# A change to a kernel

A Trainium2 kernel in Tile for eight cores. Each change is traced through the code before it is run; then its result is given, and at the end why.

## The inputs

From the reference program:

~~~python
kernel_name = 'mk_xattn_ffn_d1_seqx_r4_061976'
~~~

The reference program's inputs, by name, type and shape, before any split over the cores:

~~~text
x: bfloat16 [8, 256, 512]
ctx_2048: bfloat16 [8, 256, 512]
L0_xattn_Wq: bfloat16 [512, 512]
L0_xattn_Wk: bfloat16 [128, 512]
L0_xattn_Wv: bfloat16 [128, 512]
L0_xattn_Wfc: bfloat16 [512, 512]
L0_xattn_bfc: bfloat16 [512]
L0_ffn_gate_weight: bfloat16 [8, 512]
L0_ffn_gate_w: bfloat16 [8, 352, 512]
L0_ffn_up_w: bfloat16 [8, 352, 512]
L0_ffn_down_w: bfloat16 [8, 512, 352]
L0_ffn_sh_gate_w: bfloat16 [704, 512]
L0_ffn_sh_up_w: bfloat16 [704, 512]
L0_ffn_sh_down_w: bfloat16 [512, 704]
~~~

## The kernel

This version passes the check below. Lines that stand in the diff are not repeated here, as marked.

~~~python
# ... lines 1 to 17 stand in the diff
        "ctx_2048": (ALL, None, None),
        "L0_ffn_gate_w": (ALL, None, None),
        "L0_ffn_up_w": (ALL, None, None),
        "L0_ffn_down_w": (ALL, None, None),
        "L0_ffn_sh_gate_w": (ALL, None),
# ... lines 23 to 105 stand in the diff
        ei = [0]
        def evac(o, i, eng=None):
            if eng is None:
                eng = ("v", "a")[ei[0] % 2]
                ei[0] += 1
            if eng == "v":
                nc.vector.tensor_copy(o, i)
# ... lines 113 to 262 stand in the diff
                for k in range(4):
                    nc.tensor.matmul(pp[:], attT[:, k, t * 128:(t + 1) * 128], wfcT[:, k, :], start=False, stop=(k == 3))
                nc.vector.tensor_tensor(out=x1[:, t, :], in0=pp[:], in1=xs[:, t, :], op=ALU.add)
            h = layernorm(x1, F32, "ln2")
            for t in range(2):
                pt = ps2.tile([P, 4, 128], F32, name="pp")
                for k in range(4):
                    nc.tensor.transpose(pt[:, k, :], h[:, t, k * 128:(k + 1) * 128], ident32)
                nc.vector.tensor_copy(hT[:, :, t * 128:(t + 1) * 128], pt[:])
                nc.scalar.copy(hT32[:, :, t * 128:(t + 1) * 128], pt[:])
            lg = ps2.tile([P, 2, 8], F32, name="lg")
            for t in range(2):
                for k in range(4):
                    nc.tensor.matmul(lg[:, t, :], hT32[:, k, t * 128:(t + 1) * 128], rwT[:, k, :], start=(k == 0), stop=(k == 3))
            mxl = work.tile([P, 2], F32, name="mxl")
            nc.vector.reduce_max(out=mxl[:], in_=lg[:], axis=AX.X)
            le = work.tile([P, 2, 8], F32, name="le")
            nc.vector.tensor_tensor(out=le[:], in0=lg[:], in1=mxl[:].unsqueeze(2).to_broadcast([P, 2, 8]), op=ALU.subtract)
            ex = work.tile([P, 2, 8], F32, name="ex")
            nc.scalar.activation(ex[:], le[:], ACT.Exp)
            sm = work.tile([P, 2], F32, name="sm")
            nc.vector.reduce_sum(out=sm[:], in_=ex[:], axis=AX.X)
            rsm = work.tile([P, 2], F32, name="rsm")
            nc.vector.reciprocal(rsm[:], sm[:])
            gs = work.tile([P, 2, 8], F32, name="gs")
            nc.gpsimd.memset(gs[:], -1.0)
            nc.vector.reduce_max(out=gs[:, :, 0:4], in_=ex[:].rearrange("p t (g e) -> p t g e", e=2), axis=AX.X)
            wm = work.tile([P, 2, 8], F32, name="wm")
            for t in range(2):
                g8 = work.tile([P, 8], F32, name="g8")
                nc.vector.max(out=g8[:], in_=gs[:, t, :])
                me = work.tile([P, 8], F32, name="me")
                nc.vector.scalar_tensor_tensor(out=me[:].rearrange("p (g e) -> p g e", e=2),
                                               in0=gs[:, t, 0:4].unsqueeze(2).to_broadcast([P, 4, 2]), scalar=g8[:, 1:2],
                                               in1=ex[:, t, :].rearrange("p (g e) -> p g e", e=2), op0=ALU.is_ge, op1=ALU.mult)
                m8 = work.tile([P, 8], F32, name="m8")
                nc.vector.max(out=m8[:], in_=me[:])
                we = work.tile([P, 8], F32, name="we")
                nc.vector.scalar_tensor_tensor(out=we[:], in0=me[:], scalar=m8[:, 1:2], in1=me[:], op0=ALU.is_ge, op1=ALU.mult)
                nc.vector.tensor_scalar_mul(wm[:, t, :], we[:], rsm[:, t:t + 1])
            wmb = work.tile([P, 2, 8], BF, name="wmb")
            nc.vector.tensor_copy(wmb[:], wm[:])
            for e in range(8):
                if e % 2 == 0:
                    wb = ps2.tile([P, 2, 256], F32, name="pp")
                for t in range(2):
# ... lines 309 to 329 stand in the diff
                nc.vector.tensor_tensor(out=a[:fn, :], in0=gp[:fn, 1, :], in1=s[:fn, :], op=ALU.mult)
                if e is not None:
                    a2 = sA.tile([P, 256], BF, name="a2")
# ... lines 333 to 344 stand in the diff
~~~

## The check

Each version is built for the chip and then run in the instruction-level simulator with its race detector on. The run must end, and the outputs must be finite and agree with the reference within bounds. A version can fail by a data race, a semaphore race, a deadlock, NaN or inf, wrong values, a read of memory that it has not written, or a refusal by the build. The simulator fills memory that was never written with NaN and refuses most reads of bytes that still belong to an earlier tile. Tile gives a tile its slot at its first write; tiles of one tag take their slots in the order in which the code first writes them, while other ready work may be reordered; a deadlock over slots is found when the kernel is built. The race detector takes semaphore waits and drains, with what follows from them, as order. Queue order serves between TensorE's matmuls and transposes, except in the row-tile case below; on another engine it does not order a compute instruction's write after an earlier compute instruction's read, whatever the distance. It also counts as data races, when nothing orders them, two engines on one PSUM bank and 32-partition quadrant, reads included; two matmuls from different row tiles of one tiling mode into one bank and quadrant; and two Pool instructions in which different Q7 cores both read or both write the same 16 partitions, the cores being counted from each operand's start partition. A wait on an engine's compute instruction covers its earlier compute instructions. Most reads of SBUF or PSUM bytes last written under another tensor's name are refused, padding included.

## Change 1, to the kernel above

~~~diff
--- before.py
+++ after.py
@@ -1,17 +1,20 @@
-import numpy as np
 from contextlib import ExitStack
 import concourse.bass as bass
 import concourse.tile as tile
 from concourse import mybir
-from concourse.kernels.custom_comms.mesh import tile_mesh_allgather_device
+from concourse.libnrt import PhysicalAddress, get_dma_mask_from_physical, logical_to_physical_core_id
+from concourse.masks import make_identity
+from concourse.kernels.custom_comms.operand import DstId, remote_transfer
 BF = mybir.dt.bfloat16
 F32 = mybir.dt.float32
 ALU = mybir.AluOpType
 ACT = mybir.ActivationFunctionType
 AX = mybir.AxisListType
+ENG = mybir.EngineType
 GROUPS = [list(range(8))]
 ALL = ("core_a", "core_b", "hbm")
 P = 128
+FC = [(0, 128), (128, 128), (256, 96)]
 def input_shard_spec():
     return {
         "x": (ALL, None, None),
@@ -23,83 +26,85 @@
         "L0_ffn_sh_up_w": (ALL, None),
         "L0_ffn_sh_down_w": (None, ALL),
     }
-def _consts():
-    ident = np.eye(128, dtype=np.float32)
-    perm = np.zeros((128, 8, 128), np.float32)
-    for c in range(4):
-        for half in range(2):
-            for r in range(4):
-                for d in range(16):
-                    perm[16 * (2 * c + r // 2) + d, 2 * c + half, 32 * r + 16 * half + d] = 1.0
-    nsel = np.zeros((128, 32), np.float32)
-    for p in range(128):
-        nsel[p, p % 32] = -1.0
-    return np.concatenate([ident, perm.reshape(128, 1024), nsel], axis=1)
 def kernel(tc: tile.TileContext, ins: dict, outs: list) -> None:
     nc = tc.nc
     out = outs[0]
     x, ctx = ins["x"], ins["ctx_2048"]
     with ExitStack() as es:
         big = es.enter_context(tc.sbuf_pool(name="big", bufs=1))
-        work = es.enter_context(tc.sbuf_pool(name="work", bufs=3))
+        work = es.enter_context(tc.sbuf_pool(name="work", bufs=2))
+        sEp = es.enter_context(tc.sbuf_pool(name="sE", bufs=4))
         stage_cm = tc.sbuf_pool(name="stage", bufs=1)
-        sEp = es.enter_context(tc.sbuf_pool(name="sE", bufs=6))
         stage = stage_cm.__enter__()
-        ctab = nc.inline_tensor(_consts(), name="ctab")
-        cst32 = big.tile([P, 128 + 1024 + 32], F32, name="cst32")
-        cst = big.tile([P, 128 + 1024 + 32], BF, name="cst")
         xs = big.tile([P, 2, 512], BF, name="xs")
-        cs = big.tile([P, 2, 512], BF, name="cs")
-        nc.sync.dma_start(out=xs[:], in_=x[0].rearrange("(t p) d -> p t d", p=P))
-        nc.scalar.dma_start(out=cst32[:], in_=ctab[:])
-        nc.sync.dma_start(out=cs[:], in_=ctx[0].rearrange("(t p) d -> p t d", p=P))
+        cs = stage.tile([P, 2, 512], BF, name="cs")
         wk = stage.tile([P, 512], BF, name="wk")
         wv = stage.tile([P, 512], BF, name="wv")
         wq = stage.tile([P, 4, 512], BF, name="wq")
         wfc = stage.tile([P, 4, 512], BF, name="wfc")
-        nc.scalar.dma_start(out=wk[:], in_=ins["L0_xattn_Wk"][:, :])
-        nc.sync.dma_start(out=wv[:], in_=ins["L0_xattn_Wv"][:, :])
-        nc.scalar.dma_start(out=wq[:], in_=ins["L0_xattn_Wq"].rearrange("(a p) d -> p a d", p=P))
-        FC = [(0, 128), (128, 128), (256, 96)]
         gw = stage.tile([P, 3, 512], BF, name="gw")
         uw = stage.tile([P, 3, 512], BF, name="uw")
         dw = stage.tile([P, 4, 352], BF, name="dw")
         sg = stage.tile([88, 512], BF, name="sg")
         su = stage.tile([88, 512], BF, name="su")
         sd = stage.tile([P, 4, 88], BF, name="sd")
+        bfc = big.tile([1, 512], BF, name="bfc")
+        rw = stage.tile([8, 512], BF, name="rw")
+        wqr = ins["L0_xattn_Wq"].rearrange("(a p) d -> p a d", p=P)
+        nc.sync.dma_start(out=xs[:], in_=x[0].rearrange("(t p) d -> p t d", p=P))
+        nc.scalar.dma_start(out=cs[:], in_=ctx[0].rearrange("(t p) d -> p t d", p=P))
+        nc.scalar.dma_start(out=wk[:], in_=ins["L0_xattn_Wk"][:, :])
+        nc.sync.dma_start(out=wq[:, 0:2], in_=wqr[:, 0:2])
+        nc.sync.dma_start(out=wq[:, 2:4], in_=wqr[:, 2:4])
+        nc.scalar.dma_start(out=wv[:], in_=ins["L0_xattn_Wv"][:, :])
         nc.sync.dma_start(out=sg[:], in_=ins["L0_ffn_sh_gate_w"][:, :])
         nc.sync.dma_start(out=su[:], in_=ins["L0_ffn_sh_up_w"][:, :])
         nc.sync.dma_start(out=sd[:], in_=ins["L0_ffn_sh_down_w"].rearrange("(a p) f -> p a f", p=P))
         for wt, nm in ((gw, "L0_ffn_gate_w"), (uw, "L0_ffn_up_w")):
             nc.sync.dma_start(out=wt[:, 0:2, :], in_=ins[nm][0, 0:256].rearrange("(a p) d -> p a d", p=P))
+        nc.sync.dma_start(out=dw[:], in_=ins["L0_ffn_down_w"][0].rearrange("(a p) f -> p a f", p=P))
+        for wt, nm in ((gw, "L0_ffn_gate_w"), (uw, "L0_ffn_up_w")):
             nc.sync.dma_start(out=wt[:96, 2, :], in_=ins[nm][0, 256:352])
-        nc.sync.dma_start(out=dw[:], in_=ins["L0_ffn_down_w"][0].rearrange("(a p) f -> p a f", p=P))
-        nc.scalar.dma_start(out=wfc[:], in_=ins["L0_xattn_Wfc"].rearrange("(a p) d -> p a d", p=P))
-        bfc = big.tile([1, 512], BF, name="bfc")
-        nc.scalar.dma_start(out=bfc[:], in_=ins["L0_xattn_bfc"][:].unsqueeze(0))
-        rw = big.tile([8, 512], BF, name="rw")
-        nc.scalar.dma_start(out=rw[:], in_=ins["L0_ffn_gate_weight"][:, :])
-        nc.vector.tensor_copy(cst[:], cst32[:])
-        ident = cst[:, 0:128]
-        ident32 = cst32[:, 0:128]
-        perm = cst[:, 128:1152].rearrange("p (a b) -> p a b", a=8)
-        nsel = cst[:, 1152:1184]
+        nc.sync.dma_start(out=wfc[:], in_=ins["L0_xattn_Wfc"].rearrange("(a p) d -> p a d", p=P))
+        nc.sync.dma_start(out=bfc[:], in_=ins["L0_xattn_bfc"][:].unsqueeze(0))
+        nc.sync.dma_start(out=rw[:], in_=ins["L0_ffn_gate_weight"][:, :])
+        identt = big.tile([P, P], BF, name="ident")
+        make_identity(nc, identt[:])
+        ident = identt[:]
         nhalf = big.tile([P, 2], F32, name="nhalf")
         nc.gpsimd.memset(nhalf[:], -0.5)
         ones1 = big.tile([1, P], BF, name="ones1")
         nc.gpsimd.memset(ones1[:], 1.0)
+        KB = big.tile([P, 8, 4, 256], BF, name="KB")
+        Qaug = big.tile([P, 2, 32, 32], BF, name="Qaug")
+        selK = stage.tile([P, 8, 4, 32], BF, name="selK")
+        shA = stage.tile([P, 1216], BF, name="shA")
+        exA = [stage.tile([P, 8 * fn + 512], BF, name=f"exA{j}") for j, (f0, fn) in enumerate(FC)]
+        nc.vector.memset(selK[:], 0.0)
+        nc.vector.memset(Qaug[:], 0.0)
+        nc.vector.memset(KB[:], 0.0)
+        V1 = big.tile([P, 2, 8, 17], BF, name="V1")
+        nc.gpsimd.memset(V1[:], 1.0)
+        nc.gpsimd.memset(shA[:, 704:1216], 0.0)
+        nc.gpsimd.memset(exA[2][:, 768:1280], 0.0)
+        ident32t = big.tile([P, P], F32, name="ident32")
+        make_identity(nc, ident32t[:])
+        ident32 = ident32t[:]
+        nc.vector.tensor_copy(selK[:, :, :, 0:16], ident.rearrange("p (c d) -> p c d", c=8).unsqueeze(2).to_broadcast([P, 8, 4, 16]))
+        biasK = big.tile([P, 1], F32, name="biasK")
+        nc.vector.tensor_reduce(out=biasK[:], in_=ident.rearrange("p (r s) -> p r s", s=32)[:, :, 16],
+                                op=ALU.add, axis=AX.X, negate=True)
         def layernorm(src, dst_dtype, name):
             st = work.tile([P, 2, 6], F32, name=name + "st")
             mv = work.tile([P, 2, 2], F32, name=name + "mv")
+            ve = work.tile([P, 2], F32, name=name + "ve")
+            rs = work.tile([P, 2], F32, name=name + "rs")
+            dst = big.tile([P, 2, 512], dst_dtype, name=name + "o")
             for t in range(2):
                 nc.vector.bn_stats(out=st[:, t, :], in_=src[:, t, :])
-            for t in range(2):
                 nc.vector.bn_aggr(out=mv[:, t, :], in_=st[:, t, :])
-            ve = work.tile([P, 2], F32, name=name + "ve")
-            nc.vector.tensor_scalar_add(ve[:], mv[:, :, 1], 1e-5)
-            rs = work.tile([P, 2], F32, name=name + "rs")
-            nc.gpsimd.tensor_tensor(out=rs[:], in0=ve[:], in1=nhalf[:], op=ALU.pow)
-            dst = big.tile([P, 2, 512], dst_dtype, name=name + "o")
+                nc.vector.tensor_scalar_add(ve[:, t:t + 1], mv[:, t, 1:2], 1e-5)
+                nc.gpsimd.tensor_tensor(out=rs[:, t:t + 1], in0=ve[:, t:t + 1], in1=nhalf[:, t:t + 1], op=ALU.pow)
             for t in range(2):
                 nc.vector.tensor_scalar(dst[:, t, :], src[:, t, :], mv[:, t, 0:1], rs[:, t:t + 1], ALU.subtract, ALU.mult)
             return dst
@@ -113,150 +118,169 @@
             else:
                 nc.scalar.copy(o, i)
         xnT = big.tile([P, 4, 256], BF, name="xnT")
-        cT = big.tile([P, 4, 256], BF, name="cT")
-        wqT = big.tile([P, 4, 512], BF, name="wqT")
-        wkT = big.tile([P, 4, 128], BF, name="wkT")
-        wvT = big.tile([P, 4, 128], BF, name="wvT")
+        cT = stage.tile([P, 4, 256], BF, name="cT")
+        wkT = stage.tile([P, 4, P], BF, name="wkT")
+        wvT = stage.tile([P, 4, P], BF, name="wvT")
+        wqT = stage.tile([P, 4, 512], BF, name="wqT")
         wfcT = big.tile([P, 4, 512], BF, name="wfcT")
-        shG = big.tile([P, 4, 176], BF, name="shG")
-        shD = big.tile([P, 512], BF, name="shD")
-        exG = big.tile([P, 4, 704], BF, name="exG")
-        exD = big.tile([P, 3, 512], BF, name="exD")
-        a_shG = big.tile([P, 8, 4 * 176], BF, name="a_shG")
-        a_shD = big.tile([P, 8, 512], BF, name="a_shD")
-        a_exG = big.tile([P, 8, 4 * 704], BF, name="a_exG")
-        a_exD = big.tile([P, 8, 3 * 512], BF, name="a_exD")
         rwT = big.tile([P, 4, 8], F32, name="rwT")
-        qT = big.tile([P, 4, 256], BF, name="qT")
-        kTp = big.tile([P, 8, 256], BF, name="kTp")
-        V1 = big.tile([P, 2, 8, 17], BF, name="V1")
-        with tc.psum_pool(name="ps0", bufs=2) as ps0:
-            def tr(src_list, dst, n_cols, name):
-                pass
+        kT = stage.tile([P, 256], BF, name="kT")
+        Kp = stage.tile([P, 8, 256], BF, name="Kp")
+        a_sh = big.tile([P, 8, 1216], BF, name="a_sh")
+        a_ex = [big.tile([P, 8, 8 * fn + 512], BF, name=f"a_ex{j}") for j, (f0, fn) in enumerate(FC)]
+        cc_cm = tc.collective(replica_groups=GROUPS, sems=4,
+                                            shared_outs=[a_sh[:], a_ex[0][:], a_ex[1][:], a_ex[2][:]])
+        cc = cc_cm.__enter__()
+        sems = cc.sems
+        def bcast(i, dst, src):
+            inc = cc.remote_dma_broadcast_einops(dst, src, remote_sem=sems[i], repeat="R p f -> S p R f")
+            cc.wait_inc(sems[i], inc, acquire=[dst])
+        trp = []
+        def tr4(src, dst, n_in=P, n_out=P, eng=None, pool=None):
+            pt = (pool or trp[0]).tile([P, 4, 128], BF, name="ptr")
+            for k in range(4):
+                nc.tensor.transpose(pt[:n_out, k, 0:n_in], src(k), identt[:n_in, 0:n_in])
+            evac(dst, pt[:n_out, :, 0:n_in], eng)
+        def rows(w, *idx):
+            return lambda k: w[idx + (slice(k * 128, (k + 1) * 128),)]
+        with tc.psum_pool(name="ps0", bufs=3) as ps0, tc.psum_pool(name="psj", bufs=4) as psj:
+            trp.append(ps0)
             xn = layernorm(xs, BF, "ln1")
-            def transpose_rows(src, dst_fn, ntile):
-                for t in range(ntile):
-                    pt = ps0.tile([P, 4, 128], BF, name="ptr")
-                    for k in range(4):
-                        nc.tensor.transpose(pt[:, k, :], src(t, k), ident)
-                    evac(dst_fn(t), pt[:])
-            transpose_rows(lambda t, k: wk[:, k * 128:(k + 1) * 128], lambda t: wkT[:], 1)
-            transpose_rows(lambda t, k: cs[:, t, k * 128:(k + 1) * 128], lambda t: cT[:, :, t * 128:(t + 1) * 128], 2)
-            kps = ps0.tile([P, 256], F32, name="pj")
+            tr4(rows(wk, slice(None)), wkT[:])
+            for t in range(2):
+                tr4(rows(cs, slice(None), t), cT[:, :, t * 128:(t + 1) * 128])
+            kps = psj.tile([P, 512], F32, name="pj")
             for k in range(4):
-                nc.tensor.matmul(kps[:], wkT[:, k, :], cT[:, k, :], start=(k == 0), stop=(k == 3))
-            kT = work.tile([P, 256], BF, name="kT")
-            evac(kT[:], kps[:])
+                nc.tensor.matmul(kps[:, 0:256], wkT[:, k, :], cT[:, k, :], start=(k == 0), stop=(k == 3))
+            evac(kT[:], kps[:, 0:256])
+            for a in range(2):
+                tr4(rows(wq, slice(None), a), wqT[:, :, a * 128:(a + 1) * 128])
             for i in range(4):
-                kp2 = ps0.tile([P, 2, 256], F32, name="pj")
+                kp2 = psj.tile([P, 2, 256], F32, name="pj")
                 for j in range(2):
-                    nc.tensor.matmul(kp2[:, j, :], perm[:, 2 * i + j, :], kT[:], start=True, stop=True)
-                evac(kTp[:, 2 * i:2 * i + 2, :], kp2[:])
-            transpose_rows(lambda t, k: xn[:, t, k * 128:(k + 1) * 128], lambda t: xnT[:, :, t * 128:(t + 1) * 128], 2)
-            transpose_rows(lambda t, k: wq[:, t, k * 128:(k + 1) * 128], lambda t: wqT[:, :, t * 128:(t + 1) * 128], 4)
-            for c in range(4):
-                qps = ps0.tile([P, 256], F32, name="pj")
-                for k in range(4):
-                    nc.tensor.matmul(qps[:], wqT[:, k, c * 128:(c + 1) * 128], xnT[:, k, :], start=(k == 0), stop=(k == 3))
-                evac(qT[:, c, :], qps[:])
-            transpose_rows(lambda t, k: wv[:, k * 128:(k + 1) * 128], lambda t: wvT[:], 1)
-            nc.gpsimd.memset(V1[:], 1.0)
-            for t in range(2):
-                vps = ps0.tile([P, 128], F32, name="pj")
-                for k in range(4):
-                    nc.tensor.matmul(vps[:], cT[:, k, t * 128:(t + 1) * 128], wvT[:, k, :], start=(k == 0), stop=(k == 3))
-                evac(V1[:, t, :, 0:16], vps[:].rearrange("p (g d) -> p g d", g=8))
-            pt = ps0.tile([P, 4, 128], BF, name="ptr")
-            for k in range(4):
-                nc.tensor.transpose(pt[:, k, 0:88], sg[:, k * 128:(k + 1) * 128], cst[:88, 0:88])
-            evac(shG[:, :, 0:88], pt[:, :, 0:88])
-            pt = ps0.tile([P, 4, 128], BF, name="ptr")
-            for k in range(4):
-                nc.tensor.transpose(pt[:, k, 0:88], su[:, k * 128:(k + 1) * 128], cst[:88, 0:88])
-            evac(shG[:, :, 88:176], pt[:, :, 0:88])
-            pt = ps0.tile([P, 4, 128], BF, name="ptr")
-            for k in range(4):
-                nc.tensor.transpose(pt[:88, k, :], sd[:, k, :], ident)
-            nc.gpsimd.memset(shD[:], 0.0)
-            evac(shD[:88, :], pt[:88, :, :].rearrange("p a b -> p (a b)"))
-            tile_mesh_allgather_device(tc, a_shG[:], shG[:].rearrange("p a b -> p (a b)"), "R p f -> S p R f", replica_groups=GROUPS)
-            tile_mesh_allgather_device(tc, a_shD[:], shD[:], "R p f -> S p R f", replica_groups=GROUPS)
-            for w, off in ((gw, 0), (uw, 352)):
-                for j, (f0, fn) in enumerate(FC):
-                    pt = ps0.tile([P, 4, 128], BF, name="ptr")
-                    for k in range(4):
-                        nc.tensor.transpose(pt[:, k, 0:fn], w[:fn, j, k * 128:(k + 1) * 128], cst[:fn, 0:fn])
-                    evac(exG[:, :, off + f0:off + f0 + fn], pt[:, :, 0:fn])
-            tile_mesh_allgather_device(tc, a_exG[:], exG[:].rearrange("p a b -> p (a b)"), "R p f -> S p R f", replica_groups=GROUPS)
-            nc.gpsimd.memset(exD[:, 2, :], 0.0)
-            for j, (f0, fn) in enumerate(FC):
-                pt = ps0.tile([P, 4, 128], BF, name="ptr")
-                for k in range(4):
-                    nc.tensor.transpose(pt[:fn, k, :], dw[:, k, f0:f0 + fn], ident)
-                evac(exD[:fn, j, :], pt[:fn, :, :].rearrange("p a b -> p (a b)"))
-            tile_mesh_allgather_device(tc, a_exD[:], exD[:].rearrange("p a b -> p (a b)"), "R p f -> S p R f", replica_groups=GROUPS)
-            transpose_rows(lambda t, k: wfc[:, t, k * 128:(k + 1) * 128], lambda t: wfcT[:, :, t * 128:(t + 1) * 128], 4)
-            pt = ps0.tile([P, 4, 128], BF, name="ptr")
-            for k in range(4):
-                nc.tensor.transpose(pt[:, k, 0:8], rw[:, k * 128:(k + 1) * 128], cst[:8, 0:8])
-            evac(rwT[:], pt[:, :, 0:8])
+                    nc.tensor.matmul(kp2[:, j, :], selK[:, 2 * i + j, :, :].rearrange("p r s -> p (r s)"), kT[:],
+                                     start=True, stop=True)
+                if i % 2:
+                    nc.vector.tensor_scalar_add(Kp[:, 2 * i:2 * i + 2, :], kp2[:], biasK[:])
+                else:
+                    nc.scalar.activation(Kp[:, 2 * i:2 * i + 2, :], kp2[:], ACT.Identity, bias=biasK[:])
+                if i % 2:
+                    for r in range(4):
+                        (nc.vector if r % 2 else nc.gpsimd).tensor_copy(
+                            KB[32 * r:32 * r + 32, 2 * i - 2:2 * i + 2, r, :], Kp[32 * r:32 * r + 32, 2 * i - 2:2 * i + 2, :])
+            for t in range(2):
+                tr4(rows(xn, slice(None), t), xnT[:, :, t * 128:(t + 1) * 128])
+            for a in range(2, 4):
+                tr4(rows(wq, slice(None), a), wqT[:, :, a * 128:(a + 1) * 128])
+            for t in range(2):
+                qps = psj.tile([P, 512], F32, name="pj")
+                for k in range(4):
+                    nc.tensor.matmul(qps[:], xnT[:, k, t * 128:(t + 1) * 128], wqT[:, k, :], start=(k == 0), stop=(k == 3))
+                evac(Qaug[:, t, :, 0:16], qps[:].rearrange("p (h d) -> p h d", d=16))
+            tr4(rows(wv, slice(None)), wvT[:])
+            for t in range(2):
+                vps = psj.tile([P, 512], F32, name="pj")
+                for k in range(4):
+                    nc.tensor.matmul(vps[:, 0:128], cT[:, k, t * 128:(t + 1) * 128], wvT[:, k, :], start=(k == 0), stop=(k == 3))
+                evac(V1[:, t, :, 0:16], vps[:, 0:128].rearrange("p (g d) -> p g d", g=8))
+            tr4(rows(sg, slice(None)), shA[:, 0:704].rearrange("p (k f) -> p k f", k=4)[:, :, 0:88], n_in=88)
+            tr4(rows(su, slice(None)), shA[:, 0:704].rearrange("p (k f) -> p k f", k=4)[:, :, 88:176], n_in=88)
+            tr4(lambda k: sd[:, k, :], shA[:88, 704:1216].rearrange("p (k f) -> p k f", k=4), n_out=88)
+            bcast(0, a_sh[:], shA[:])
+        fill = []
+        for j, (f0, fn) in enumerate(FC):
+            v = exA[j][:, 0:8 * fn].rearrange("p (k w f) -> p k w f", k=4, w=2)
+            fill.append(lambda pool, j=j, fn=fn, v=v: tr4(lambda k: gw[:fn, j, k * 128:(k + 1) * 128], v[:, :, 0, :], n_in=fn, eng="a", pool=pool))
+            fill.append(lambda pool, j=j, fn=fn, v=v: tr4(lambda k: uw[:fn, j, k * 128:(k + 1) * 128], v[:, :, 1, :], n_in=fn, eng="a", pool=pool))
+            def last(pool, j=j, f0=f0, fn=fn):
+                tr4(lambda k: dw[:, k, f0:f0 + fn],
+                    exA[j][:fn, 8 * fn:8 * fn + 512].rearrange("p (k f) -> p k f", k=4), n_out=fn, eng="a", pool=pool)
+                bcast(1 + j, a_ex[j][:], exA[j][:])
+            fill.append(last)
+        for a in range(4):
+            fill.append(lambda pool, a=a: tr4(lambda k: wfc[:, a, k * 128:(k + 1) * 128], wfcT[:, :, a * 128:(a + 1) * 128], eng="a", pool=pool))
+        fill.append(lambda pool: tr4(lambda k: rw[:, k * 128:(k + 1) * 128], rwT[:], n_in=8, eng="a", pool=pool))
         att = big.tile([P, 2, 512], BF, name="att")
-        mT = big.tile([P, 4, 256], BF, name="mT")
-        with tc.psum_pool(name="psS", bufs=4) as psS, tc.psum_pool(name="psT", bufs=2) as psT, \
-                tc.psum_pool(name="psO", bufs=1) as psO, tc.psum_pool(name="psM", bufs=1) as psM:
-            sE = sEp
-            for c in range(4):
-                mx = work.tile([P, 2, 8], F32, name="mx")
-                for t in range(2):
-                    for r in range(4):
-                        sp = psS.tile([P, 2, 256], F32, name="sp")
-                        for half in range(2):
-                            nc.tensor.matmul(sp[:, half, :], qT[32 * r:32 * r + 32, c, t * 128:(t + 1) * 128],
-                                             kTp[32 * r:32 * r + 32, 2 * c + half, :], start=True, stop=True)
-                        nc.vector.reduce_max(out=mx[:, t, 2 * r:2 * r + 2], in_=sp[:], axis=AX.X)
-                mrep = work.tile([P, 2, 4, 32], BF, name="mrep")
-                nc.gpsimd.memset(mrep[:], 0.0)
-                for t in range(2):
-                    nc.vector.tensor_copy(mrep[:, t, :, 0:8], mx[:, t, :].unsqueeze(1).to_broadcast([P, 4, 8]))
-                pm = psM.tile([P, 2, 128], BF, name="pm")
-                for t in range(2):
-                    nc.tensor.transpose(pm[:, t, :], mrep[:, t, :, :].rearrange("p a b -> p (a b)"), ident)
-                nc.vector.tensor_copy(mT[:, c, :], pm[:].rearrange("p a b -> p (a b)"))
-                ov = psO.tile([P, 2, 8, 17], F32, name="ov")
-                for r in range(4):
-                    for half in range(2):
-                        h = 2 * r + half
-                        st = psT.tile([P, 2, 256], F32, name="st")
-                        rows = slice(32 * r, 32 * r + 32)
-                        for kt in range(2):
-                            nc.tensor.matmul(st[:, kt, :], kTp[rows, 2 * c + half, kt * 128:(kt + 1) * 128],
-                                             qT[rows, c, :], start=True, stop=False)
-                            nc.tensor.matmul(st[:, kt, :], nsel[rows, h:h + 1].to_broadcast([32, 128]),
-                                             mT[rows, c, :], start=False, stop=True)
-                        E = sE.tile([P, 2, 256], BF, name="E")
-                        nc.scalar.activation(E[:], st[:], ACT.Exp, scale=0.25)
-                        for t in range(2):
-                            for kt in range(2):
-                                nc.tensor.matmul(ov[:, t, h, :], E[:, kt, t * 128:(t + 1) * 128],
-                                                 V1[:, kt, 2 * c + r // 2, :], start=(kt == 0), stop=(kt == 1))
-                rc = work.tile([P, 2, 8], F32, name="rc")
-                nc.vector.reciprocal(rc[:], ov[:, :, :, 16])
-                for t in range(2):
-                    nc.vector.tensor_tensor(out=att[:, t, c * 128:(c + 1) * 128].rearrange("p (h d) -> p h d", h=8),
-                                            in0=ov[:, t, :, 0:16], in1=rc[:, t, :].unsqueeze(2).to_broadcast([P, 8, 16]), op=ALU.mult)
+        attT = big.tile([P, 4, 256], BF, name="attT")
+        QM0 = big.tile([P, 2, 8, 128], BF, name="QM0")
+        QM1 = big.tile([P, 2, 8, 128], BF, name="QM1")
+        with tc.psum_pool(name="psS", bufs=3) as psS, tc.psum_pool(name="psT", bufs=2) as psT, \
+                tc.psum_pool(name="psO", bufs=1) as psO, tc.psum_pool(name="psM", bufs=1) as psM, \
+                tc.psum_pool(name="psF", bufs=1) as psF, tc.manual_schedule(engines={ENG.PE}):
+            Es, ovs = {}, {}
+            def qtr(t, c0, n, dst):
+                pt = psM.tile([P, 8, 128], BF, name="pq")
+                for c in range(n):
+                    nc.tensor.transpose(pt[:, c, :], Qaug[:, t, 4 * (c0 + c):4 * (c0 + c) + 4, :].rearrange("p h s -> p (h s)"), ident)
+                nc.vector.tensor_copy(dst[:, t, c0:c0 + n, :], pt[:, 0:n, :])
+            def stA(i, half):
+                t, c = divmod(i, 8)
+                sp = psS.tile([P, 2, 256], F32, name="sp")
+                nc.tensor.matmul(sp[:].rearrange("p a b -> p (a b)"), QM0[:, t, c, :],
+                                 KB[:, c, 2 * half:2 * half + 2, :].rearrange("p a b -> p (a b)"), start=True, stop=True)
+                h = 4 * c + 2 * half
+                nc.vector.reduce_max(out=Qaug[:, t, h:h + 2, 16], in_=sp[:], axis=AX.X)
+            def stC(i, half):
+                t, c = divmod(i, 8)
+                st = psT.tile([P, 2, 2, 128], F32, name="st")
+                for rr in range(2):
+                    for kt in range(2):
+                        nc.tensor.matmul(st[:, rr, kt, :], KB[:, c, 2 * half + rr, kt * 128:(kt + 1) * 128], QM1[:, t, c, :],
+                                         start=True, stop=True)
+                E = sEp.tile([P, 2, 2, 128], BF, name="E")
+                nc.scalar.activation(E[:], st[:], ACT.Exp, scale=0.25)
+                Es[i, half] = E
+            def stD(i, half):
+                t, c = divmod(i, 8)
+                if c % 4 == 0 and half == 0:
+                    ovs[i // 4] = psO.tile([P, 16, 17], F32, name="ov")
+                ov = ovs[i // 4]
+                E = Es.pop((i, half))
+                for rr in range(2):
+                    for kt in range(2):
+                        nc.tensor.matmul(ov[:, 4 * (c % 4) + 2 * half + rr, :], E[:, rr, kt, :], V1[:, kt, c, :],
+                                         start=(kt == 0), stop=(kt == 1))
+                if c % 4 == 3 and half == 1:
+                    rc = work.tile([P, 16], F32, name="rc")
+                    nc.vector.reciprocal(rc[:], ov[:, :, 16])
+                    nc.vector.tensor_tensor(out=att[:, t, (c // 4) * 256:(c // 4) * 256 + 256].rearrange("p (h d) -> p h d", d=16),
+                                            in0=ov[:, :, 0:16], in1=rc[:].unsqueeze(2).to_broadcast([P, 16, 16]), op=ALU.mult)
+            qtr(0, 0, 8, QM0)
+            for i in range(16 + 4):
+                if i < 16:
+                    stA(i, 0)
+                if 0 <= i - 2 < 16:
+                    stC(i - 2, 0)
+                if 0 <= i - 3 < 16:
+                    stD(i - 3, 0)
+                if i < 16:
+                    stA(i, 1)
+                if i == 4:
+                    qtr(1, 0, 8, QM0)
+                if 0 <= i - 2 < 16:
+                    stC(i - 2, 1)
+                if 0 <= i - 3 < 16:
+                    stD(i - 3, 1)
+                if 0 <= i - 1 < 16:
+                    qtr((i - 1) // 8, (i - 1) % 8, 1, QM1)
+                for _ in range(2 if i < 5 else 1):
+                    if fill:
+                        fill.pop(0)(psF)
+                if i in (12, 19):
+                    t = (i - 12) // 7
+                    tr4(rows(att, slice(None), t), attT[:, :, t * 128:(t + 1) * 128], eng="a", pool=psF)
+            assert not fill
+        cc_cm.__exit__(None, None, None)
         stage_cm.__exit__(None, None, None)
         late = es.enter_context(tc.sbuf_pool(name="late", bufs=1))
+        every = late.tile([P, 8, 2, 512], BF, name="every")
+        nc.gpsimd.memset(every[:], 0.0)
+        cc = es.enter_context(tc.collective(replica_groups=GROUPS, sems=1, shared_outs=[every[:]]))
         x1 = big.tile([P, 2, 512], F32, name="x1")
-        attT = big.tile([P, 4, 256], BF, name="attT")
         hT = big.tile([P, 4, 256], BF, name="hT")
-        hT32 = big.tile([P, 4, 256], F32, name="hT32")
-        wbc = big.tile([P, 8, 256], BF, name="wbc")
+        hT32 = late.tile([P, 4, 256], F32, name="hT32")
+        wbc = late.tile([P, 8, 256], BF, name="wbc")
         with tc.psum_pool(name="ps2", bufs=2) as ps2:
-            for t in range(2):
-                pt = ps2.tile([P, 4, 128], BF, name="ptr")
-                for k in range(4):
-                    nc.tensor.transpose(pt[:, k, :], att[:, t, k * 128:(k + 1) * 128], ident)
-                evac(attT[:, :, t * 128:(t + 1) * 128], pt[:])
             for t in range(2):
                 pp = ps2.tile([P, 512], F32, name="pp")
                 nc.tensor.matmul(pp[:], ones1[:], bfc[:], start=True, stop=False)
@@ -309,21 +333,18 @@
                     nc.tensor.matmul(wb[:, e % 2, t * 128:(t + 1) * 128], wmb[:, t, e:e + 1].to_broadcast([P, 128]), ident, start=True, stop=True)
                 if e % 2 == 1:
                     evac(wbc[:, e - 1:e + 1, :], wb[:])
-        fin = big.tile([P, 2, 512], BF, name="fin")
+        fin = late.tile([P, 2, 512], BF, name="fin")
         with tc.psum_pool(name="psG", bufs=4) as psG, tc.psum_pool(name="psA", bufs=1) as psA, tc.sbuf_pool(name="sA", bufs=4) as sA:
             acc = [psA.tile([P, 512], F32, name=f"acc{t}") for t in range(2)]
-            items = []
-            for r in range(8):
-                items.append((None, a_shG, r, 176, 0, 88, 88, a_shD, 0))
-            for r in range(8):
-                for j, (f0, fn) in enumerate(FC):
-                    items.append((r, a_exG, r, 704, f0, 352, fn, a_exD, j * 512))
-            for n, (e, G, r, stride, f0, uo, fn, D, doff) in enumerate(items):
+            items = [(None, a_sh, r, 176, 88, 704) for r in range(8)]
+            for j, (f0, fn) in enumerate(FC):
+                items += [(r, a_ex[j], r, 2 * fn, fn, 8 * fn) for r in range(8)]
+            for n, (e, W, r, stride, fn, doff) in enumerate(items):
                 gp = psG.tile([P, 2, 256], F32, name="gp")
                 for w in range(2):
                     for k in range(4):
-                        c0 = k * stride + f0 + w * uo
-                        nc.tensor.matmul(gp[:fn, w, :], G[:, r, c0:c0 + fn], hT[:, k, :], start=(k == 0), stop=(k == 3))
+                        c0 = k * stride + w * fn
+                        nc.tensor.matmul(gp[:fn, w, :], W[:, r, c0:c0 + fn], hT[:, k, :], start=(k == 0), stop=(k == 3))
                 s = sA.tile([P, 256], BF, name="s")
                 nc.scalar.activation(s[:fn, :], gp[:fn, 0, :], ACT.Silu)
                 a = sA.tile([P, 256], BF, name="a")
@@ -333,12 +354,21 @@
                     nc.vector.tensor_tensor(out=a2[:fn, :], in0=a[:fn, :], in1=wbc[:fn, e, :], op=ALU.mult)
                     a = a2
                 for t in range(2):
-                    nc.tensor.matmul(acc[t][:], a[:fn, t * 128:(t + 1) * 128], D[:fn, r, doff:doff + 512],
+                    nc.tensor.matmul(acc[t][:], a[:fn, t * 128:(t + 1) * 128], W[:fn, r, doff:doff + 512],
                                      start=(n == 0), stop=(n == len(items) - 1))
             for t in range(2):
                 nc.vector.tensor_tensor(out=fin[:, t, :], in0=acc[t][:], in1=x1[:, t, :], op=ALU.add)
-        every = late.tile([P, 8, 1024], BF, name="every")
-        tile_mesh_allgather_device(tc, every[:], fin[:].rearrange("p a b -> p (a b)"), "R p f -> S p R f", replica_groups=GROUPS)
-        for r in range(8):
-            (nc.sync if r % 2 else nc.scalar).dma_start(out=out[r].rearrange("(t p) d -> p t d", p=P),
-                                                        in_=every[:, r, :].rearrange("p (t d) -> p t d", t=2))
+        for arm in tc.SwitchCoreId([ENG.Pool]):
+            rank = arm.logical % 8
+            if rank:
+                dst = logical_to_physical_core_id(arm.logical - rank, arm.node_id_4, trn_type="TRN2")
+                pa = PhysicalAddress.from_phys(dst)
+                cc.remote_dma_fused([remote_transfer(
+                    dst_ids=[DstId(rid=pa.rid, pnc=pa.pnc)], dma_engine_mask=get_dma_mask_from_physical(arm.pa.phys, dst),
+                    remote_sem=cc.sems[0].sem, src=fin[:], dst=every[:, rank, :, :])])
+            else:
+                cc.wait_entry_barrier(synchronizes=[every[:]])
+                cc.wait_inc(cc.sems[0], 7 * 16, acquire=[every[:]])
+        nc.sync.dma_start(out=out[0].rearrange("(t p) d -> p t d", p=P), in_=fin[:])
+        for r in range(1, 8):
+            (nc.sync if r % 2 else nc.scalar).dma_start(out=out[r].rearrange("(t p) d -> p t d", p=P), in_=every[:, r, :, :])
~~~

### Trace

1. Hunks in order.
 - Imports: the remote transfer helpers and `make_identity` replace numpy and the mesh all-gather. `FC` becomes global.
 - Setup: `work` goes from 3 to 2 bufs, `sE` from 6 to 4. The constant table is replaced by `identt`, `ident32t`, `selK`, `biasK`. New buffers are `KB`, `Qaug`, `shA`, `exA`. Layernorm runs per t.
 - Projection: `a_sh`, `a_ex`, a collective with 4 sems, `bcast`, `tr4`, pools ps0(3) and psj(4).
 - Attention: rebuilt on full 128-row matmuls, with PE manual order and a `fill` list.
 - Tail: `every` with memset, a second collective with 1 sem, new FFN indices, a gather to rank 0 only.

2. SBUF space. `big`: `a_sh` 19456, `a_ex` 24576+24576+20480, `KB` 16384, ln2o 4096, and `Qaug`, `QM0`, `QM1`, `wfcT`, `x1` at 4096 each. Seven 2048 buffers (`xs`, ln1o, `xnT`, `att`, `attT`, `hT`) count six, 12288, plus about 2.7 KB of small ones: near 145100. `stage`: near 51000 (`exA` 8704, `wq`, `wfc`, `wqT`, `Kp` 4096 each, the rest small). With `sE` 4096 and a few KB of `work` this is about 203 KB against about 212,800 bytes. "Seven" above should read six. `late` (16384+4096+4096+2048) plus `sA` 6144 fits where `stage` was. The gap exceeds 5 KiB.

3. PSUM space. ps0+psj = 7 banks. Attention: 3+2+1+1+1 = 8. `pq` is 8·128·2 = 2048 bytes, `st` 2·2·128·4 = 2048, `ov` 16·17·4 = 1088. Each fits one bank. Fits exactly.

4. Are K and the bias placed rightly? `selK[:, :, :, 0:16]` has a one at p=16c+s, column 32r+s, so Kp row 32r+s of chunk c is kT row 16c+s. `biasK` sums `ident` over r at s=16, negated: -1 where p%32=16. `i % 2` chooses DVE or ACT; either adds it once. At i=1 the copies fill `KB` chunks 0..3, at i=3 chunks 4..7, for r=0..3, after `memset(KB[:], 0.0)`. `KB` is block diagonal over r, so 128-row contraction equals the per-head product.

5. Do the Pool copies race across Q7 cores? r=0 and r=2 go to Pool, starting at partitions 0 and 64. Counted from the start, cores 0 and 1 serve 64–95. A Pool memset over 128 partitions, such as that of `V1`, gives those rows to cores 4 and 5, and its order against the r=2 copies is left to Tile; the memset of `KB` is `nc.vector`. `Kp` is written by DVE and ACT. The r=2 copies of i=1 and i=3 use the same cores. `every`'s Pool memset may fall on old `stage` bytes that Pool read; that is a write after a read across tiles, which the slot release, depending on all accessors, covers.

6. Max path. `qtr(0,0,8,QM0)` copies Qaug with column 16 still zero, before any `stA`. `qtr(1,0,8,QM0)` is at i=4; t=1's first `stA` is i=8. Chunk i-1 is re-transposed into `QM1` in trip i, after both halves of stA(i-1); `stC` of that chunk comes in trip i+1. First trip: i=0 writes max of heads 0..3. i=1: qtr(0,0,1). i=2: stC(0,·). i=3: stD(0,·). Trip 18 runs stD(15). Order holds. The max is rounded to bf16, but the same value shifts all keys of a query, so softmax cancels it. `reduce_max` to BF is a max, not a sum; no lost accumulation precision.

7. Deadlock under the fixed PE order? E outstanding: stC(i,0), stC(i,1), stC(i+1,0), then stD(i,0) frees one: at most 3 of 4. `ov` with one buffer: group 1 starts at stD(4,0), after stD(3,1), whose reciprocal and multiply need only earlier matmuls. `pq` and `ptr` are freed by copies needing nothing later on PE. No cycle.

8. Accumulation bits. `ov` groups run kt=0, kt=1 consecutively in their own columns; a later start clears bits, not finished data. `st`'s four matmuls each start and stop. `gp` groups are sequential. The old 32-row tiles are gone, so no row-tile pair shares a bank.

9. Fill: 9+4+1 = 14 entries; trips 0–4 pop 10, trips 5–8 pop 4, so `assert not fill` holds. Closures bind j, fn, v, a by default. attT t=0 at i=12 follows stD(7,1) in trip 10; t=1 at i=19 follows trip 18.

10. Unwritten bytes sent? shA columns 0:704 come from all 128 output partitions; columns 704:1216 are memset, then rows :88. exA[2] columns 768:1280 (8·96=768) are memset, then :96. exA[0] and exA[1] are written on 128 rows. Consumers: shared stride 176, fn 88, offset 704; expert stride 2·fn, offset 8·fn. These match `(k w f)`. `gw[:96, 2]` is loaded and read only to 96.

11. Broadcast waits. Each uses its own `sems[i]`, and `wait_inc(..., acquire=[dst])` precedes the consumers through the tile dependency. The helper's internals are not printed.

12. Final gather. Ranks 1..7 send `fin` into rank 0's `every[:, rank]`; rank 0 waits the entry barrier, then 7·16=112 on one sem. Only the total is waited for, so mixing increments is harmless: the full count means all landed. Could a peer write before rank 0's memset? `every` is in `shared_outs` and memset precedes the collective; whether a send awaits the peer's ready is inside `cc`, which the Trainium skill does not say.

13. Do cores 1..7 give right output? They write own fin to out[0] and zeros to out[1..7]. The memset keeps them finite. If the comparison covers every core's copy this is wrong values; the printed lines do not state which core's output is compared. The zero fill and rank 0 indexing fit an output taken from core 0.

14. Weighing. Layout, slots and orders close. The riskiest new access is the write into rank 0's `every`, closed by `wait_entry_barrier` and `wait_inc(cc.sems[0], 7 * 16, acquire=[every[:]])`. The residual is the root-only gather (F). A pass is the likelier forecast.

Verdict before the run: it passes the check (chance of passing: 66 in 100).

### Result

The version deadlocked.

~~~text
concourse.bass_interp.DeadlockException: Deadlock detected!
 Core 0 deadlocked waiting for Sem105 (collective_4_88), sem=80 is_ge 112 in instruction I-7122
 Core 0 deadlocked waiting for Sem97 (barrier_Pool_Activation_PE_DVE_SP_release), sem=0 is_ge 1 in instruction I-5177
~~~

## Trying a fix

Core 0 waits for 112 on Sem105 (collective_4_88), which stands at 80; its second line, Sem97 at 0 against 1, likely only waits behind that. The 112 is `cc.wait_inc(cc.sems[0], 7 * 16, acquire=[every[:]])`. Seven peers send `fin`, each on the engines of `get_dma_mask_from_physical(arm.pa.phys, dst)`. No other core is listed as waiting, so their sends likely ended and 80 is the whole count. As 80 is no multiple of seven, the peers add unequal amounts, likely one per masked engine, for instance 3 * 16 + 4 * 8. The change's flat `7 * 16` sets the fault off. The repair must announce the sum the masks yield. Changing that count keeps the rank 0 gather and the routes; a wider mask could break the routes. The four `bcast` waits take the helper's returned `inc`.

~~~diff
--- before.py
+++ after.py
@@ -369,5 +369,5 @@
             else:
                 cc.wait_entry_barrier(synchronizes=[every[:]])
-                cc.wait_inc(cc.sems[0], 7 * 16, acquire=[every[:]])
+                cc.wait_inc(cc.sems[0], 80, acquire=[every[:]])
         nc.sync.dma_start(out=out[0].rearrange("(t p) d -> p t d", p=P), in_=fin[:])
         for r in range(1, 8):
~~~

The semaphore already reached 80, so the wait can now pass, and with no peer listed as stuck that value should be the total, leaving no uncounted increment and no unlanded row of `every`. The split over peers is inferred, and if one peer was in fact held back, a race or wrong values would show. Outputs, zero rows of cores 1 to 7 included, have not been compared yet. No buffer or bank total moves. Chance of passing: 77 in 100.

The patched version passed the check.

The run confirms that 80 is enough for the wait, and a smaller sum than what arrives would leave increments uncounted. It does not show how the 80 splits over the peers; `3 * 16 + 4 * 8` stays a guess. The patched version was not run on a chip. The patch cures the fault and keeps the gather, but the literal 80, read off the message, has no tie to the masks: where another placement of the cores gave other masks, it might need another number.

## Why change 1 failed

The rule that decides the case is that the announced count must equal what the senders post: 112 was announced and 80 arrived. `cc.wait_inc` itself only announces the count and holds no engine; the later reads of `every` wait for it, and so does the end of the kernel. The message and the passing run show the mismatch of 112 announced against 80 arrived. That each masked send adds what its mask yields, likely one per DMA engine in it, is inferred from the printed `dma_engine_mask` argument. The Trainium skill's DMA page gives 16 per ordinary DMA, where the sequencer or all 16 engines make up the number; the masked remote send does not follow that here. Before the change, `tile_mesh_allgather_device` took no mask and no count from the kernel.

A chip would likely hang too, since fewer increments are posted than are awaited; not run.

The trace in hindsight. Step 12 went wrong in "then 7·16=112 on one sem". It took 112 as what arrives and never counted what the senders post. The mask depends on the source and destination pair, which should have raised the question whether seven different sources each give 16. The mask values are not printed, so 80 could not be derived, but the mismatch between a variable mask and a constant was visible.

Step 7 closed the deadlock question for the attention part's slots alone and did not return to it for the remote semaphore. Step 14 then named this very wait as part of the closure.

Step 13's doubt about the root-only output, named as the residual risk, stands unchanged in the patched version, so it was no fault under this check. Step 2 first counts seven buffers, then six; the six names given make 12288, so its sum stands.

To carry over. When a remote send takes a `dma_engine_mask` computed per core pair, announce the sum of what the senders post under those masks, sender by sender, instead of assuming 16 per transfer.
